# A change to a kernel

A Trainium2 kernel in raw Bass. Each change is traced through the code before it is run; then its result is given, and at the end why.

## The inputs

From the reference program:

~~~python
kernel_name = 'mk_xattn_ffn_d1_seqx_r8_f685d3'
~~~

The reference program's inputs, by name, type and shape:

~~~text
x: float32 [4, 256, 256]
ctx_512: float32 [4, 256, 64]
L0_xattn_Wq: float32 [64, 64]
L0_xattn_Wk: float32 [64, 64]
L0_xattn_gamma_raw: float32 []
L0_ffn_gate_w: float32 [8, 256]
L0_ffn_w1: float32 [8, 128, 256]
L0_ffn_w2: float32 [8, 256, 128]
L0_ffn_w3: float32 [8, 128, 256]
L0_ffn_ws1: float32 [128, 256]
L0_ffn_ws2: float32 [256, 128]
L0_ffn_ws3: float32 [128, 256]
~~~

## The kernel

This version passes the check below. Parts that the changes do not touch are left out, as marked.

~~~python
import concourse.bass as bass
from concourse import mybir
from contextlib import ExitStack
F32 = mybir.dt.float32
F32R = mybir.dt.float32r
ALU = mybir.AluOpType
ACT = mybir.ActivationFunctionType
P = 128
B = 4
N = 256
D = 256
DC = 64
HEADS = 4
T = N // P
KD = D // P
E = 8
INTER = 128
TOPK = int(N * 0.3)
SIM_SCALE = 1.0 / (float(DC // HEADS) ** 0.5 * HEADS)
# ... lines 20 to 30 stand in the diff
            return es.enter_context(nc.sbuf_tensor(name, shape, dt))
        def pb(name):
            return es.enter_context(nc.psum_tensor(name, [P, 512], F32))
        def sem(name):
            return es.enter_context(nc.semaphore(name))
        x_sb = sb("x_sb", [P, B, T, D])
        ctx_sb = sb("ctx_sb", [DC, B * N])
        wqk_sb = sb("wqk_sb", [DC, 2, DC])
        gamma_sb = sb("gamma_sb", [P, 1])
        gate_sb = sb("gate_sb", [P, KD, E])
        gate_r = sb("gate_r", [P, KD, 2, E], F32R)
        up_raw = sb("up_raw", [P, 1 + E, 2, KD, INTER])
        up_hi = sb("up_hi", [P, 1 + E, 2, KD, INTER], F32R)
        up_lo = sb("up_lo", [P, 1 + E, 2, KD, INTER], F32R)
        dn_raw = sb("dn_raw", [P, 1 + E, D])
        dn_hi = sb("dn_hi", [P, 1 + E, D], F32R)
        dn_lo = sb("dn_lo", [P, 1 + E, D], F32R)
        ident = sb("ident", [P, P])
# ... lines 49 to 54 stand in the diff
        g_quarter = sb("g_quarter", [P, 1])
        qkT = sb("qkT", [DC, 2, N])
# ... lines 57 to 62 stand in the diff
        mv1 = sb("mv1", [P, T, 2])
        var1 = sb("var1", [P, T])
        rs1 = sb("rs1", [P, T])
# ... lines 66 to 69 left out
        ln1 = sb("ln1", [P, T, N])
        base = sb("base", [P, T, N])
# ... lines 72 to 74 left out
        var2 = sb("var2", [P, T])
        rs2 = sb("rs2", [P, T])
        z = sb("z", [P, T, D])
# ... lines 78 to 83 stand in the diff
        rest = sb("rest", [P, T, E + FILL])
        lgd = sb("lgd", [P, T, E])
        ex = sb("ex", [P, T, E])
        exs = sb("exs", [P, T])
        exr = sb("exr", [P, T])
        chosen = sb("chosen", [P, T, E])
        exc = sb("exc", [P, T, E])
        comb = sb("comb", [P, T, E])
        comb_r = sb("comb_r", [P, T, 2, E], F32R)
        combT = sb("combT", [2 * E, N], F32R)
# ... lines 94 to 98 left out
        fin = [sb(f"fin{b}", [P, T, D]) for b in range(B)]
        ps_a = pb("ps_a")
        ps_b = pb("ps_b")
        ps_h = [pb("ps_h0"), pb("ps_h1")]
# ... lines 103 to 108 stand in the diff
        gate_in = sem("gate_in")
        w_in = [sem(f"w_in{s}") for s in range(SLOTS)]
        pool_self = sem("pool_self")
        act_self = sem("act_self")
# ... lines 113 to 124 stand in the diff
        sim_ready = sem("sim_ready")
# ... lines 126 to 131 stand in the diff
        maskT_ready = sem("maskT_ready")
        x1_ready = sem("x1_ready")
        stats2_ready = sem("stats2_ready")
# ... lines 135 to 144 left out
        combT_copied = sem("combT_copied")
# ... lines 146 to 153 left out
        down_done = sem("down_done")
        fin_ready = sem("fin_ready")
        out_done = sem("out_done")
# ... lines 157 to 168 stand in the diff
            for s in range(1, SLOTS):
                e = 2 * s - 2
# ... lines 171 to 176 stand in the diff
                sp.wait_ge(fin_ready, b + 1)
                sp.dma_start(out[b].rearrange("(t p) d -> p t d", p=P), fin[b][:, :, :]).then_inc(out_done, 16)
            sp.wait_ge(out_done, 16 * B)
        @block.gpsimd
        def _(pool):
            done = [0]
            def link(ins):
                done[0] += 1
# ... lines 185 to 192 stand in the diff
                pool.wait_ge(w_hi, 2 * s + 2)
                nc.gpsimd.tensor_tensor(dn_lo[:, a:z_], dn_raw[:, a:z_], dn_hi[:, a:z_].bitcast(F32),
                                        ALU.subtract).then_inc(w_lo, 1)
            def norm1(b):
                pool.wait_ge(stats1_ready, b + 1)
                link(nc.gpsimd.tensor_scalar(var1[:, :], mv1[:, :, 1], 1e-5, None, ALU.add))
                link(nc.gpsimd.tensor_tensor(rs1[:, :], var1[:, :], minus_half[:, :], ALU.pow))
                if b == 0:
                    pool.wait_ge(gamma_ready, 1)
                link(nc.gpsimd.tensor_scalar(c1[:, :], rs1[:, :], g_rest[:, 0:1], None, ALU.mult))
                nc.gpsimd.tensor_scalar(sc1[:, :], c1[:, :], 1.0, None, ALU.add)
                link(nc.gpsimd.tensor_tensor(mc1[:, :], mv1[:, :, 0], c1[:, :], ALU.mult))
                link(nc.gpsimd.tensor_scalar(bi1[:, :], mc1[:, :], -1.0, None, ALU.mult))
                for t in range(T):
# ... lines 207 to 212 stand in the diff
                                        ALU.mult, ALU.add).then_inc(sig_ready, 1)
            def add_masked(b):
                pool.wait_ge(masked_ready, T * (b + 1))
                nc.gpsimd.tensor_tensor(base[:, :, :], ln1[:, :, :], masked[:, :, :],
                                        ALU.add).then_inc(base_ready, 1)
            def norm2(b):
                pool.wait_ge(stats2_ready, b + 1)
                link(nc.gpsimd.tensor_scalar(var2[:, :], mv2[:, :, 1], 1e-5, None, ALU.add))
                nc.gpsimd.tensor_tensor(rs2[:, :], var2[:, :], minus_half[:, :], ALU.pow).then_inc(rs2_ready, 1)
            def exps(b):
                pool.wait_ge(lgd_ready, b + 1)
                nc.gpsimd.tensor_tensor(ex[:, :, :], euler[:, :, :], lgd[:, :, :], ALU.pow).then_inc(exp_ready, 1)
            def low_g(b, s):
                i = SLOTS * b + s
                w = N * len(experts_of(s))
# ... lines 228 to 272 stand in the diff
                act.wait_ge(w_in[s], 48)
                nc.scalar.activation(up_hi[:, a:z_], up_raw[:, a:z_], ACT.Copy).then_inc(w_hi, 1)
# ... lines 275 to 288 stand in the diff
                if b >= 2:
# ... lines 290 to 295 stand in the diff
                    act.wait_ge(spread_ready, 4 * b)
                nc.scalar.activation(combT[:, :], ps_a[0:2 * E, 0:N], ACT.Copy).then_inc(combT_copied, 1)
            def silu(b, s):
                i = SLOTS * b + s
                w = N * len(experts_of(s))
                act.wait_ge(h_ready, i + 1)
                if i >= 2:
                    act.wait_ge(prod_ready, i - 1)
                nc.scalar.activation(sil[i % 2][:, :w], ps_h[i % 2][:, :w], ACT.Silu).then_inc(silu_ready, 1)
            def high_g(b, s):
                i = SLOTS * b + s
                w = N * len(experts_of(s))
                if s == 0:
                    act.wait_ge(prod_ready, i + 1)
                else:
                    act.wait_ge(gc_ready, 4 * b + s)
                if i >= 3:
                    act.wait_ge(down_done, i - 2)
                nc.scalar.activation(g_hi[i % 3][:, :w], gc[i % 2][:, :w], ACT.Copy).then_inc(ghi_ready, 1)
            copy_qk(0)
# ... lines 316 to 341 stand in the diff
            def link(ins):
                done[0] += 1
                ins.then_inc(dve_self, 1)
                dve.wait_ge(dve_self, done[0])
            def stats(src, st, mv, ready):
                for t in range(T):
                    last = nc.vector.bn_stats(st[:, t, :], src[:, t, :])
                link(last)
                for t in range(T):
                    last = nc.vector.bn_aggr(mv[:, t, :], st[:, t, :])
                last.then_inc(ready, 1)
            def norm1(b):
                dve.wait_ge(x_in[b], 16)
# ... lines 355 to 384 stand in the diff
                if b >= 2:
                    dve.wait_ge(fin_ready, b - 1)
                nc.vector.tensor_tensor(x1[b % 2][:, :, :], base[:, :, :],
                                        ps_a[:, :].rearrange("p (t n) -> p t n", t=T), ALU.add).then_inc(x1_ready, 1)
                dve.wait_ge(x1_ready, b + 1)
                stats(x1[b % 2], st2, mv2, stats2_ready)
            def norm2(b):
                dve.wait_ge(rs2_ready, b + 1)
                dve.wait_ge(stats2_ready, b + 1)
                for t in range(T):
                    nc.vector.tensor_scalar(z[:, t, :], x1[b % 2][:, t, :], mv2[:, t, 0:1], rs2[:, t:t + 1],
                                            ALU.subtract, ALU.mult).then_inc(z_ready, 1)
            def low_z(b):
                dve.wait_ge(zhi_ready, b + 1)
                nc.vector.tensor_tensor(z_lo[b % 2][:, :, :], ps_b[:, :].rearrange("p (k n) -> p k n", k=KD),
                                        z_hi[b % 2][:, :, :].bitcast(F32), ALU.subtract).then_inc(zlo_ready, 1)
            def route_a(b):
                dve.wait_ge(logits_ready, b + 1)
                link(nc.vector.tensor_copy(lgp[:, :, :, :],
                                           ps_a[:, 0:T * 2 * E].rearrange("p (t a e) -> p t a e", t=T, a=2)))
                link(nc.vector.tensor_tensor(lgx[:, :, 0:E], lgp[:, :, 0, :], lgp[:, :, 1, :], ALU.add))
                for t in range(T):
                    last = nc.vector.max(lg8[:, t, :], lgx[:, t, 0:E])
                link(last)
                nc.vector.tensor_copy(take[:, :, 0:2], lg8[:, :, 0:2]).then_inc(dve_self, 1)
# ... lines 410 to 412 left out
                nc.vector.tensor_tensor(lgd[:, :, :], lgx[:, :, 0:E], lg8[:, :, 0:1].broadcast_to([P, T, E]),
                                        ALU.subtract).then_inc(lgd_ready, 1)
                dve.wait_ge(dve_self, done[0])
                for t in range(T):
                    last = nc.vector.match_replace(out=rest[:, t, :], in_to_replace=take[:, t, :],
                                                   in_values=lgx[:, t, :], imm_value=LOWEST)
                link(last)
                link(nc.vector.tensor_tensor(chosen[:, :, :], lgx[:, :, 0:E], rest[:, :, 0:E], ALU.not_equal))
            def route_b(b):
                dve.wait_ge(exp_ready, b + 1)
                nc.vector.tensor_reduce(exs[:, :], ex[:, :, :], axis=mybir.AxisListType.X, op=ALU.add)\
                    .then_inc(dve_self, 1)
                done[0] += 1
                nc.vector.tensor_tensor(exc[:, :, :], ex[:, :, :], chosen[:, :, :], ALU.mult)
                dve.wait_ge(dve_self, done[0])
                link(nc.vector.reciprocal(exr[:, :], exs[:, :]))
                link(nc.vector.tensor_tensor(comb[:, :, :], exc[:, :, :],
                                             exr[:, :].unsqueeze(2).broadcast_to([P, T, E]), ALU.mult))
                link(nc.vector.tensor_copy(comb_r[:, :, 0, :], comb[:, :, :]))
                nc.vector.tensor_tensor(comb_r[:, :, 1, :], comb[:, :, :], comb_r[:, :, 0, :].bitcast(F32),
                                        ALU.subtract).then_inc(comb_ready, 1)
            def gate_values(b, s):
                i = SLOTS * b + s
                w = N * len(experts_of(s))
                dve.wait_ge(silu_ready, i + 1)
                dve.wait_ge(u_ready, i + 1)
                if i >= 2:
                    dve.wait_ge(glo_ready, i - 1)
                if s == 0:
                    nc.vector.tensor_tensor(gc[i % 2][:, :w], sil[i % 2][:, :w], ps_u[i % 2][:, :w],
                                            ALU.mult).then_inc(prod_ready, 1)
                else:
                    nc.vector.tensor_tensor(prod[:, :w], sil[i % 2][:, :w], ps_u[i % 2][:, :w],
                                            ALU.mult).then_inc(prod_ready, 1)
                    dve.wait_ge(prod_ready, i + 1)
                    dve.wait_ge(spread_ready, 4 * b + s)
                    nc.vector.tensor_tensor(gc[i % 2][:, :w], prod[:, :w], ps_c[:, :w],
                                            ALU.mult).then_inc(gc_ready, 1)
            def residual2(b):
                dve.wait_ge(down_done, SLOTS * (b + 1))
# ... lines 453 to 464 stand in the diff
            residual1(0)
            norm2(0)
            low_z(0)
            dve.wait_ge(consts_ready, 1)
# ... lines 469 to 519 stand in the diff
                        last = nc.tensor.transpose(ps_a[:, j * N + t * P:j * N + (t + 1) * P],
                                                   masked[:, t, j * P:(j + 1) * P], ident[:, :])
                last.then_inc(maskT_ready, 1)
            def transpose_z(b):
                pe.wait_ge(tanh_ready, b + 1)
                for t in range(T):
                    pe.wait_ge(z_ready, T * b + t + 1)
                    for k in range(KD):
                        last = nc.tensor.transpose(ps_b[:, k * N + t * P:k * N + (t + 1) * P],
                                                   z[:, t, k * P:(k + 1) * P], ident[:, :])
                last.then_inc(zT_ready, 1)
            def logits(b):
                pe.wait_ge(zhi_ready, b + 1)
                if b == 0:
# ... lines 534 to 548 stand in the diff
                for t in range(T):
                    last = nc.tensor.transpose(ps_a[0:2 * E, t * P:(t + 1) * P],
                                               comb_r[:, t, :, :].rearrange("p a e -> p (a e)").bitcast(F32),
                                               ident[:, :])
                last.then_inc(combT_ready, 1)
            def up(b, s):
# ... lines 555 to 561 stand in the diff
                for a, (bank, ready) in enumerate(((ps_h, h_ready), (ps_u, u_ready))):
                    for n, e in enumerate(experts_of(s)):
                        dst = bank[i % 2][:, n * N:(n + 1) * N]
                        m = 0
                        for w, zz in ((up_hi, z_hi), (up_lo, z_hi), (up_hi, z_lo)):
                            for k in range(KD):
                                last = nc.tensor.matmul(dst, w[:, e, a, k, :], zz[b % 2][:, k, :],
                                                        start=(m == 0), stop=(m == 3 * KD - 1))
                                m += 1
                    last.then_inc(ready, 1)
            def spread(b, s):
# ... lines 573 to 579 stand in the diff
                    last = nc.tensor.matmul(ps_c[:, n * N:(n + 1) * N], pick_r[:, 2 * s - 2 + n, :], combT[:, :],
                                            start=True, stop=True)
                last.then_inc(spread_ready, 1)
            def down(b, s):
                i = SLOTS * b + s
                if s == 0 and b >= 1:
                    pe.wait_ge(fin_ready, b)
                pe.wait_ge(ghi_ready, i + 1)
                pe.wait_ge(glo_ready, i + 1)
                for n, e in enumerate(experts_of(s)):
                    for t in range(T):
                        tok = slice(n * N + t * P, n * N + (t + 1) * P)
                        for m, (g, w) in enumerate(((g_hi, dn_hi), (g_hi, dn_lo), (g_lo, dn_hi))):
                            last = nc.tensor.matmul(ps_y[:, t * D:(t + 1) * D], g[i % 3][:, tok], w[:, e, :],
                                                    start=(s == 0 and t == 0 and m == 0),
                                                    stop=(s == SLOTS - 1 and n == 1 and m == 2),
                                                    skip_group_check=True)
# ... lines 597 to 626 stand in the diff
    from concourse.bass_utils import run_bass_kernel_spmd
    f = {k: np.asarray(v) for k, v in inputs.items()}
    def up_layout(w):
        e = w.shape[0]
        return w.transpose(2, 0, 1).reshape(KD, P, e, INTER).transpose(1, 2, 0, 3)
# ... lines 632 to 639 stand in the diff
        "w3t": up_layout(f["L0_ffn_w3"]),
        "w2t": f["L0_ffn_w2"].transpose(2, 0, 1),
        "ws1t": up_layout(f["L0_ffn_ws1"][None])[:, 0],
        "ws3t": up_layout(f["L0_ffn_ws3"][None])[:, 0],
        "ws2t": f["L0_ffn_ws2"].T,
    }
    arrays = {f"in_{k}": np.ascontiguousarray(v) for k, v in arrays.items()}
# ... lines 647 to 649 left out
    args.append(nc.dram_tensor("out_x", (B, N, D), F32, kind="ExternalOutput").ap())
    attention_ffn(nc, *args)
    r = run_bass_kernel_spmd(nc, [arrays], core_ids=[0])
    return r.results[0]["out_x"]
~~~

## The check

Each version is built for the chip and then run in the instruction-level simulator with its race detector on. The run must end, and the outputs must be finite and agree with the reference within bounds. A version can fail by a data race, a semaphore race, a deadlock, NaN or inf, wrong values, a read of memory that it has not written, or a refusal by the build. The simulator fills memory that was never written with NaN and refuses most reads of bytes that still belong to an earlier tile.

## Change 1, to the kernel above

~~~diff
--- before.py
+++ after.py
@@ -20,11 +20,15 @@
 LOWEST = -3.0e38
 ROUNDS = (TOPK + 7) // 8
 KTH = (TOPK - 1) % 8
+WINDOW = 16
+AIM = TOPK - WINDOW // 2 - 1
+FIRST_PIVOT = 0.6
+DENSITY = 105.0
 FILL = 6
 SLOTS = 1 + E // 2
 def experts_of(slot):
     return [0] if slot == 0 else [2 * slot - 1, 2 * slot]
-def attention_ffn(nc, x, ctxT, wqT, wkT, gamma, gateT, w1t, w3t, w2t, ws1t, ws3t, ws2t, out):
+def attention_ffn(nc, x, ctxT, wqkT, gamma, gateT, w1t, w3t, w2t, ws1t, ws3t, ws2t, out):
     es = ExitStack()
     with es:
         def sb(name, shape, dt=F32):
@@ -49,6 +53,9 @@
         pick = sb("pick", [2 * E, E, P])
         pick_r = sb("pick_r", [2 * E, E, P], F32R)
         minus_half = sb("minus_half", [P, T])
+        plus_half = sb("plus_half", [P, T])
+        ones = sb("ones", [P, 1])
+        above = sb("above", [P, T, WINDOW])
         euler = sb("euler", [P, T, E])
         g_tanh = sb("g_tanh", [P, 1])
         g_rest = sb("g_rest", [P, 1])
@@ -57,6 +64,20 @@
         scores = sb("scores", [P, T, N])
         left = sb("left", [P, T, N])
         top8 = sb("top8", [P, T, 8])
+        st0 = sb("st0", [P, T, 6])
+        mv0 = sb("mv0", [P, T, 2])
+        dev = sb("dev", [P, T])
+        step = sb("step", [P, T])
+        pivot = [sb(f"pivot{i}", [P, T]) for i in range(3)]
+        delta = sb("delta", [P, T])
+        count = sb("count", [P, T])
+        over = sb("over", [P, T, N])
+        near = sb("near", [P, T, WINDOW])
+        place = sb("place", [P, T, WINDOW])
+        hit = sb("hit", [P, 1])
+        hits = sb("hits", [1, 1], mybir.dt.int32)
+        kth_pick = sb("kth_pick", [P, T, WINDOW])
+        kth = sb("kth", [P, T])
         sig = sb("sig", [P, T, N])
         masked = sb("masked", [P, T, N])
         st1 = sb("st1", [P, T, 6])
@@ -78,6 +99,7 @@
         z_hi = [sb(f"z_hi{i}", [P, KD, N], F32R) for i in range(2)]
         z_lo = [sb(f"z_lo{i}", [P, KD, N], F32R) for i in range(2)]
         lgx = sb("lgx", [P, T, E + FILL])
+        lgT = sb("lgT", [2 * E, N])
         lgp = sb("lgp", [P, T, 2, E])
         lg8 = sb("lg8", [P, T, 8])
         take = sb("take", [P, T, 8])
@@ -103,6 +125,7 @@
         ps_u = [pb("ps_u0"), pb("ps_u1")]
         ps_c = pb("ps_c")
         ps_y = pb("ps_y")
+        ctx0_in = sem("ctx0_in")
         ctx_in = sem("ctx_in")
         x_in = [sem(f"x_in{b}") for b in range(B)]
         gamma_in = sem("gamma_in")
@@ -113,12 +136,15 @@
         dve_self = sem("dve_self")
         ident_ready = sem("ident_ready")
         pick_ready = sem("pick_ready")
+        pick_rounded = sem("pick_rounded")
         consts_ready = sem("consts_ready")
+        above_ready = sem("above_ready")
         gamma_tanh = sem("gamma_tanh")
         gamma_ready = sem("gamma_ready")
         gate_hi = sem("gate_hi")
         gate_ready = sem("gate_ready")
         w_hi = sem("w_hi")
+        w_lo0 = sem("w_lo0")
         w_lo = sem("w_lo")
         qk_ready = sem("qk_ready")
         qk_copied = sem("qk_copied")
@@ -126,6 +152,14 @@
         sim_copied = sem("sim_copied")
         tanh_ready = sem("tanh_ready")
         sig_ready = sem("sig_ready")
+        stats0_ready = sem("stats0_ready")
+        step_ready = sem("step_ready")
+        pivot_ready = sem("pivot_ready")
+        hit_ready = sem("hit_ready")
+        hits_ready = sem("hits_ready")
+        fallback = [sem(f"fallback{b}") for b in range(B)]
+        lgT_ready = sem("lgT_ready")
+        lgT_copied = sem("lgT_copied")
         stats1_ready = sem("stats1_ready")
         base_ready = sem("base_ready")
         masked_ready = sem("masked_ready")
@@ -157,12 +191,9 @@
         block = es.enter_context(nc.Block())
         @block.sync
         def _(sp):
-            sp.dma_start(ctx_sb[:, :], ctxT).then_inc(ctx_in, 16)
-            sp.dma_start(wqk_sb[:, 0, :], wqT).then_inc(ctx_in, 16)
-            sp.dma_start(wqk_sb[:, 1, :], wkT).then_inc(ctx_in, 16)
+            sp.dma_start(wqk_sb[:, :, :], wqkT).then_inc(ctx0_in, 16)
+            sp.dma_start(ctx_sb[:, 0:N], ctxT[:, 0:N]).then_inc(ctx0_in, 16)
             sp.dma_start(x_sb[:, 0, :, :], x[0].rearrange("(t p) d -> p t d", p=P)).then_inc(x_in[0], 16)
-            sp.dma_start(gamma_sb[:, :], gamma.partition_broadcast(P)).then_inc(gamma_in, 16)
-            sp.dma_start(gate_sb[:, :, :], gateT).then_inc(gate_in, 16)
             sp.dma_start(up_raw[:, 0, 0, :, :], ws1t).then_inc(w_in[0], 16)
             sp.dma_start(up_raw[:, 0, 1, :, :], ws3t).then_inc(w_in[0], 16)
             sp.dma_start(dn_raw[:, 0, :], ws2t).then_inc(w_in[0], 16)
@@ -171,6 +202,8 @@
                 sp.dma_start(up_raw[:, 1 + e:3 + e, 0, :, :], w1t[:, e:e + 2, :, :]).then_inc(w_in[s], 16)
                 sp.dma_start(up_raw[:, 1 + e:3 + e, 1, :, :], w3t[:, e:e + 2, :, :]).then_inc(w_in[s], 16)
                 sp.dma_start(dn_raw[:, 1 + e:3 + e, :], w2t[:, e:e + 2, :]).then_inc(w_in[s], 16)
+                if s == 1:
+                    sp.dma_start(ctx_sb[:, N:], ctxT[:, N:]).then_inc(ctx_in, 16)
             for b in range(1, B):
                 sp.dma_start(x_sb[:, b, :, :], x[b].rearrange("(t p) d -> p t d", p=P)).then_inc(x_in[b], 16)
             for b in range(B):
@@ -185,8 +218,7 @@
                 ins.then_inc(pool_self, 1)
                 pool.wait_ge(pool_self, done[0])
             def lower_parts(s):
-                ps = experts_of(s)
-                a, z_ = ps[0], ps[-1] + 1
+                a, z_ = 2 * s - 1, 2 * s + 1
                 pool.wait_ge(w_hi, 2 * s + 1)
                 nc.gpsimd.tensor_tensor(up_lo[:, a:z_], up_raw[:, a:z_], up_hi[:, a:z_].bitcast(F32),
                                         ALU.subtract).then_inc(w_lo, 1)
@@ -207,6 +239,10 @@
                     last = nc.gpsimd.tensor_scalar(ln1[:, t, :], x_sb[:, b, t, :], sc1[:, t:t + 1],
                                                    bi1[:, t:t + 1], ALU.mult, ALU.add)
                 link(last)
+            def deviation(b):
+                pool.wait_ge(stats0_ready, b + 1)
+                link(nc.gpsimd.tensor_tensor(dev[:, :], mv0[:, :, 1], plus_half[:, :], ALU.pow))
+                nc.gpsimd.tensor_scalar(step[:, :], dev[:, :], 1.0 / DENSITY, None, ALU.mult).then_inc(step_ready, 1)
             def sigmoid(b):
                 pool.wait_ge(tanh_ready, b + 1)
                 nc.gpsimd.tensor_scalar(sig[:, :, :], sig[:, :, :], g_quarter[:, 0:1], g_quarter[:, 0:1],
@@ -228,45 +264,61 @@
                 pool.wait_ge(ghi_ready, i + 1)
                 nc.gpsimd.tensor_tensor(g_lo[i % 3][:, :w], gc[i % 2][:, :w], g_hi[i % 3][:, :w].bitcast(F32),
                                         ALU.subtract).then_inc(glo_ready, 1)
+            nc.gpsimd.memset(plus_half[:, :], 0.5)
+            nc.gpsimd.memset(minus_half[:, :], -0.5)
             nc.gpsimd.memset(ident[:, :], 0.0).then_inc(ident_ready, 1)
             pool.wait_ge(ident_ready, 1)
             nc.gpsimd.affine_select(out=ident[:, :], in_=ident[:, :], compare_op=ALU.not_equal, fill=1.0, base=0,
                                     pattern=[[-1, P]], channel_multiplier=1).then_inc(ident_ready, 1)
-            nc.gpsimd.memset(minus_half[:, :], -0.5)
+            nc.gpsimd.memset(ones[:, :], 1.0)
+            nc.gpsimd.iota(above[:, :, :], pattern=[[0, T], [-1, WINDOW]], base=TOPK - 1, channel_multiplier=0,
+                           allow_small_or_imprecise_dtypes=True).then_inc(above_ready, 1)
             nc.gpsimd.memset(euler[:, :, :], 2.718281828459045)
             nc.gpsimd.memset(lgx[:, :, :], LOWEST)
             nc.gpsimd.memset(take[:, :, :], LOWEST).then_inc(consts_ready, 1)
-            pool.wait_ge(consts_ready, 1)
+            deviation(0)
+            norm1(0)
+            sigmoid(0)
+            lower_parts(1)
             link(nc.gpsimd.memset(pick[:, :, :], 0.0))
             for half in range(2):
-                link(nc.gpsimd.affine_select(out=pick[:, :, :], in_=pick[:, :, :], compare_op=ALU.not_equal, fill=1.0,
-                                             base=-E * half, pattern=[[-1, E], [0, P]], channel_multiplier=1))
-            nc.gpsimd.tensor_copy(pick_r[:, :, :], pick[:, :, :]).then_inc(pick_ready, 1)
-            norm1(0)
-            lower_parts(0)
-            sigmoid(0)
-            for s in range(1, SLOTS):
-                lower_parts(s)
+                last = nc.gpsimd.affine_select(out=pick[:, :, :], in_=pick[:, :, :], compare_op=ALU.not_equal,
+                                               fill=1.0, base=-E * half, pattern=[[-1, E], [0, P]],
+                                               channel_multiplier=1)
+                if half == 0:
+                    link(last)
+            last.then_inc(pick_ready, 1)
+            lower_parts(2)
             add_masked(0)
             norm2(0)
+            lower_parts(3)
             exps(0)
+            lower_parts(4)
             for b in range(B):
                 low_g(b, 0)
+                if b == 0:
+                    sigmoid(1)
+                    deviation(1)
                 if b + 1 < B:
                     norm1(b + 1)
                 low_g(b, 1)
-                if b + 1 < B:
-                    sigmoid(b + 1)
                 low_g(b, 2)
+                if b + 1 < B:
+                    add_masked(b + 1)
                 low_g(b, 3)
+                if b + 1 < B:
+                    norm2(b + 1)
                 low_g(b, 4)
                 if b + 1 < B:
-                    add_masked(b + 1)
-                    norm2(b + 1)
                     exps(b + 1)
+                if b + 2 < B:
+                    sigmoid(b + 2)
+                    deviation(b + 2)
         @block.scalar
         def _(act):
             nc.scalar.preload_act_table(ACT.Silu)
+            act.dma_start(gamma_sb[:, :], gamma.partition_broadcast(P)).then_inc(gamma_in, 16)
+            act.dma_start(gate_sb[:, :, :], gateT).then_inc(gate_in, 16)
             def upper_parts(s):
                 ps = experts_of(s)
                 a, z_ = ps[0], ps[-1] + 1
@@ -275,14 +327,16 @@
                 nc.scalar.activation(dn_hi[:, a:z_], dn_raw[:, a:z_], ACT.Copy).then_inc(w_hi, 1)
             def copy_qk(b):
                 act.wait_ge(qk_ready, b + 1)
-                nc.scalar.activation(qkT[:, :, :], ps_b[0:DC, :].rearrange("p (a n) -> p a n", a=2),
-                                     ACT.Copy).then_inc(qk_copied, 1)
+                for a in range(2):
+                    nc.scalar.activation(qkT[:, a, :], ps_b[a * DC:(a + 1) * DC, 0:N], ACT.Copy)\
+                        .then_inc(qk_copied, 1)
             def copy_scores(b):
-                act.wait_ge(sim_ready, b + 1)
                 v = ps_b[:, :].rearrange("p (t n) -> p t n", t=T)
                 if b >= 1:
                     act.wait_ge(masked_ready, T * b)
-                nc.scalar.activation(scores[:, :, :], v, ACT.Copy).then_inc(sim_copied, 1)
+                for t in range(T):
+                    act.wait_ge(sim_ready, b + 1)
+                    nc.scalar.activation(scores[:, t, :], v[:, t, :], ACT.Copy).then_inc(sim_copied, 1)
                 nc.scalar.activation(sig[:, :, :], v, ACT.Tanh, scale=SIM_SCALE / 2).then_inc(tanh_ready, 1)
             def high_z(b):
                 act.wait_ge(zT_ready, b + 1)
@@ -290,6 +344,9 @@
                     act.wait_ge(u_ready, SLOTS * (b - 1))
                 nc.scalar.activation(z_hi[b % 2][:, :, :], ps_b[:, :].rearrange("p (k n) -> p k n", k=KD),
                                      ACT.Copy).then_inc(zhi_ready, 1)
+            def copy_logits(b):
+                act.wait_ge(lgT_ready, b + 1)
+                nc.scalar.activation(lgT[:, :], ps_a[0:2 * E, 0:N], ACT.Copy).then_inc(lgT_copied, 1)
             def copy_combT(b):
                 act.wait_ge(combT_ready, b + 1)
                 if b >= 1:
@@ -316,26 +373,36 @@
             copy_scores(0)
             act.wait_ge(gamma_in, 16)
             nc.scalar.activation(g_tanh[:, :], gamma_sb[:, :], ACT.Tanh, scale=0.5).then_inc(gamma_tanh, 1)
+            for s in range(SLOTS):
+                upper_parts(s)
             act.wait_ge(gate_in, 16)
             nc.scalar.activation(gate_r[:, :, 0, :], gate_sb[:, :, :], ACT.Copy).then_inc(gate_hi, 1)
-            for s in range(SLOTS):
-                upper_parts(s)
+            act.wait_ge(pick_ready, 1)
+            nc.scalar.activation(pick_r[:, :, :], pick[:, :, :], ACT.Copy).then_inc(pick_rounded, 1)
             high_z(0)
+            copy_logits(0)
+            copy_qk(1)
             for b in range(B):
                 silu(b, 0)
                 high_g(b, 0)
-                if b + 1 < B:
-                    copy_qk(b + 1)
+                if b == 0:
+                    copy_scores(1)
                 silu(b, 1)
-                if b + 1 < B:
-                    copy_scores(b + 1)
                 copy_combT(b)
                 high_g(b, 1)
-                for s in range(2, SLOTS):
-                    silu(b, s)
-                    high_g(b, s)
+                silu(b, 2)
+                high_g(b, 2)
+                silu(b, 3)
+                high_g(b, 3)
                 if b + 1 < B:
                     high_z(b + 1)
+                silu(b, 4)
+                if b + 1 < B:
+                    copy_logits(b + 1)
+                high_g(b, 4)
+                if b + 2 < B:
+                    copy_qk(b + 2)
+                    copy_scores(b + 2)
         @block.vector
         def _(dve):
             done = [0]
@@ -355,30 +422,91 @@
                 if b >= 1:
                     dve.wait_ge(base_ready, b)
                 stats(x_sb[:, b], st1, mv1, stats1_ready)
-            def topk(b, first, last_):
-                if first == 0:
-                    dve.wait_ge(sim_copied, b + 1)
-                for r in range(first, last_):
-                    for t in range(T):
+            def above_pivot(b, n):
+                for t in range(T):
+                    last = nc.vector.tensor_scalar(over[:, t, :], scores[:, t, :], pivot[n][:, t:t + 1], 0.0,
+                                                   ALU.is_gt, ALU.add, accum_out=count[:, t:t + 1])
+                return last
+            def score_stats(b):
+                for t in range(T):
+                    dve.wait_ge(sim_copied, T * b + t + 1)
+                    last = nc.vector.bn_stats(st0[:, t, :], scores[:, t, :])
+                link(last)
+                for t in range(T):
+                    last = nc.vector.bn_aggr(mv0[:, t, :], st0[:, t, :])
+                last.then_inc(stats0_ready, 1)
+            def find_pivot(b):
+                dve.wait_ge(stats0_ready, b + 1)
+                dve.wait_ge(step_ready, b + 1)
+                link(nc.vector.scalar_tensor_tensor(pivot[0][:, :], dev[:, :], FIRST_PIVOT, mv0[:, :, 0],
+                                                    ALU.mult, ALU.add))
+                for n in range(2):
+                    link(above_pivot(b, n))
+                    link(nc.vector.scalar_tensor_tensor(delta[:, :], count[:, :], float(AIM), step[:, :],
+                                                        ALU.subtract, ALU.mult))
+                    link(nc.vector.tensor_tensor(pivot[n + 1][:, :], pivot[n][:, :], delta[:, :], ALU.add))
+            def drop_above(b):
+                link(above_pivot(b, 2))
+                link(nc.vector.scalar_tensor_tensor(left[:, :, :], over[:, :, :], LOWEST, scores[:, :, :],
+                                                    ALU.mult, ALU.add))
+            def take_near(b):
+                for t in range(T):
+                    nc.vector.max(near[:, t, 0:8], left[:, t, :]).then_inc(dve_self, 1)
+                    done[0] += 1
+                for t in range(T):
+                    dve.wait_ge(dve_self, done[0] - 1)
+                    nc.vector.match_replace(out=left[:, t, :], in_to_replace=near[:, t, 0:8],
+                                            in_values=left[:, t, :], imm_value=LOWEST).then_inc(dve_self, 1)
+                    done[0] += 1
+                for t in range(T):
+                    dve.wait_ge(dve_self, done[0] - 1 + t)
+                    last = nc.vector.max(near[:, t, 8:16], left[:, t, :])
+                dve.wait_ge(above_ready, 1)
+                link(nc.vector.tensor_tensor(place[:, :, :], above[:, :, :],
+                                             count[:, :].unsqueeze(2).broadcast_to([P, T, WINDOW]), ALU.is_equal))
+                if b >= 1:
+                    dve.wait_ge(hits_ready, b)
+                nc.vector.tensor_reduce(hit[:, :], place[:, :, :], axis=mybir.AxisListType.XY, op=ALU.add)\
+                    .then_inc(hit_ready, 1)
+                last = nc.vector.tensor_tensor(kth_pick[:, :, :], near[:, :, :], place[:, :, :], ALU.mult)
+                link(last)
+                link(nc.vector.tensor_reduce(kth[:, :], kth_pick[:, :, :], axis=mybir.AxisListType.X, op=ALU.add))
+            def check_hits(b):
+                dve.wait_ge(hits_ready, b + 1)
+                link(nc.vector.tensor_copy(hits[:, :], ps_a[0:1, 0:1]))
+                all_hits = dve.value_load(hits[0:1, 0:1], min_val=0, max_val=N)
+                with dve.If(all_hits < N):
+                    n = 0
+                    for r in range(ROUNDS):
                         src = scores if r == 0 else left
-                        if r > 0:
-                            dve.wait_ge(dve_self, done[0] - T + 1)
-                        nc.vector.max(top8[:, t, :], src[:, t, :]).then_inc(dve_self, 1)
-                        done[0] += 1
-                    if r == ROUNDS - 1:
-                        break
-                    for t in range(T):
-                        src = scores if r == 0 else left
-                        dve.wait_ge(dve_self, done[0] - T + 1)
-                        nc.vector.match_replace(out=left[:, t, :], in_to_replace=top8[:, t, :],
-                                                in_values=src[:, t, :], imm_value=LOWEST).then_inc(dve_self, 1)
-                        done[0] += 1
+                        for t in range(T):
+                            if r > 0:
+                                dve.wait_ge(fallback[b], n - 1)
+                            nc.vector.max(top8[:, t, :], src[:, t, :]).then_inc(fallback[b], 1)
+                            n += 1
+                        if r == ROUNDS - 1:
+                            break
+                        for t in range(T):
+                            dve.wait_ge(fallback[b], n - 1)
+                            nc.vector.match_replace(out=left[:, t, :], in_to_replace=top8[:, t, :],
+                                                    in_values=src[:, t, :], imm_value=LOWEST)\
+                                .then_inc(fallback[b], 1)
+                            n += 1
+                    dve.wait_ge(fallback[b], n)
+                    nc.vector.tensor_copy(kth[:, :], top8[:, :, KTH]).then_inc(fallback[b], 1)
+                    dve.wait_ge(fallback[b], n + 1)
             def mask(b):
                 dve.wait_ge(sig_ready, b + 1)
-                dve.wait_ge(dve_self, done[0])
-                for t in range(T):
-                    nc.vector.scalar_tensor_tensor(masked[:, t, :], scores[:, t, :], top8[:, t, KTH:KTH + 1],
+                for t in range(T):
+                    nc.vector.scalar_tensor_tensor(masked[:, t, :], scores[:, t, :], kth[:, t:t + 1],
                                                    sig[:, t, :], ALU.is_ge, ALU.mult).then_inc(masked_ready, 1)
+            def lower_parts0():
+                dve.wait_ge(w_hi, 1)
+                nc.vector.tensor_tensor(up_lo[:, 0], up_raw[:, 0], up_hi[:, 0].bitcast(F32),
+                                        ALU.subtract).then_inc(w_lo0, 1)
+                dve.wait_ge(w_hi, 2)
+                nc.vector.tensor_tensor(dn_lo[:, 0], dn_raw[:, 0], dn_hi[:, 0].bitcast(F32),
+                                        ALU.subtract).then_inc(w_lo0, 1)
             def residual1(b):
                 dve.wait_ge(maskT_ready, b + 1)
                 dve.wait_ge(base_ready, b + 1)
@@ -453,12 +581,17 @@
                 nc.vector.tensor_tensor(fin[b][:, :, :], x1[b % 2][:, :, :],
                                         ps_y[:, :].rearrange("p (t d) -> p t d", t=T), ALU.add).then_inc(fin_ready, 1)
             norm1(0)
+            score_stats(0)
             dve.wait_ge(gamma_tanh, 1)
             nc.vector.tensor_scalar(g_rest[:, :], g_tanh[:, :], -0.5, 0.5, ALU.mult, ALU.add)
             nc.vector.tensor_scalar(g_quarter[:, :], g_tanh[:, :], 0.125, 0.125, ALU.mult, ALU.add)\
                 .then_inc(gamma_ready, 1)
-            topk(0, 0, ROUNDS)
+            find_pivot(0)
+            drop_above(0)
+            take_near(0)
+            check_hits(0)
             mask(0)
+            lower_parts0()
             dve.wait_ge(gate_hi, 1)
             nc.vector.tensor_tensor(gate_r[:, :, 1, :], gate_sb[:, :, :], gate_r[:, :, 0, :].bitcast(F32),
                                     ALU.subtract).then_inc(gate_ready, 1)
@@ -469,51 +602,63 @@
             route_a(0)
             for b in range(B):
                 gate_values(b, 0)
-                route_b(b)
+                if b == 0:
+                    route_b(0)
+                    score_stats(1)
                 if b + 1 < B:
                     norm1(b + 1)
+                if b == 0:
+                    find_pivot(1)
+                if b >= 1:
+                    residual2(b - 1)
+                if b + 1 < B:
+                    drop_above(b + 1)
                 gate_values(b, 1)
                 if b + 1 < B:
-                    topk(b + 1, 0, 3)
+                    take_near(b + 1)
                 gate_values(b, 2)
                 if b + 1 < B:
-                    topk(b + 1, 3, 6)
+                    check_hits(b + 1)
+                    mask(b + 1)
                 gate_values(b, 3)
                 if b + 1 < B:
-                    topk(b + 1, 6, 9)
-                gate_values(b, 4)
-                if b + 1 < B:
-                    topk(b + 1, 9, ROUNDS)
-                    mask(b + 1)
                     residual1(b + 1)
                     norm2(b + 1)
                     low_z(b + 1)
-                    residual2(b)
+                gate_values(b, 4)
+                if b + 1 < B:
                     route_a(b + 1)
-                else:
-                    residual2(b)
+                if b + 2 < B:
+                    score_stats(b + 2)
+                if b + 1 < B:
+                    route_b(b + 1)
+                if b + 2 < B:
+                    find_pivot(b + 2)
+            residual2(B - 1)
         @block.tensor
         def _(pe):
             def project(b):
                 if b == 0:
-                    pe.wait_ge(ctx_in, 48)
+                    pe.wait_ge(ctx0_in, 32)
                 else:
+                    pe.wait_ge(ctx_in, 16)
                     pe.wait_ge(zlo_ready, b)
-                for a in range(2):
-                    last = nc.tensor.matmul(ps_b[0:DC, a * N:(a + 1) * N], wqk_sb[:, a, :],
-                                            ctx_sb[:, b * N:(b + 1) * N], start=True, stop=True)
-                last.then_inc(qk_ready, 1)
+                nc.tensor.matmul(ps_b[:, 0:N], wqk_sb[:, :, :].rearrange("p a c -> p (a c)"),
+                                 ctx_sb[:, b * N:(b + 1) * N], start=True, stop=True).then_inc(qk_ready, 1)
             def similar(b):
-                pe.wait_ge(qk_copied, b + 1)
+                pe.wait_ge(qk_copied, 2 * b + 2)
                 for t in range(T):
                     last = nc.tensor.matmul(ps_b[:, t * N:(t + 1) * N], qkT[:, 0, t * P:(t + 1) * P], qkT[:, 1, :],
                                             start=True, stop=True)
                 last.then_inc(sim_ready, 1)
+            def sum_hits(b):
+                if b >= 1:
+                    pe.wait_ge(combT_copied, b)
+                pe.wait_ge(ident_ready, 2)
+                pe.wait_ge(above_ready, 1)
+                pe.wait_ge(hit_ready, b + 1)
+                nc.tensor.matmul(ps_a[0:1, 0:1], ones[:, :], hit[:, :], start=True, stop=True).then_inc(hits_ready, 1)
             def transpose_masked(b):
-                if b == 0:
-                    pe.wait_ge(ident_ready, 2)
-                else:
-                    pe.wait_ge(combT_copied, b)
                 for t in range(T):
                     pe.wait_ge(masked_ready, T * b + t + 1)
                     for j in range(T):
@@ -534,15 +679,18 @@
                     pe.wait_ge(gate_ready, 1)
                 pe.wait_ge(zlo_ready, b + 1)
                 pe.wait_ge(x1_ready, b + 1)
-                for t in range(T):
-                    n = 0
-                    for zz in (z_hi, z_lo):
-                        for k in range(KD):
-                            last = nc.tensor.matmul(ps_a[:, t * 2 * E:(t + 1) * 2 * E],
-                                                    zz[b % 2][:, k, t * P:(t + 1) * P],
-                                                    gate_r[:, k, :, :].rearrange("p a e -> p (a e)"),
-                                                    start=(n == 0), stop=(n == 2 * KD - 1))
-                            n += 1
+                n = 0
+                for zz in (z_hi, z_lo):
+                    for k in range(KD):
+                        last = nc.tensor.matmul(ps_a[0:2 * E, 0:N], gate_r[:, k, :, :].rearrange("p a e -> p (a e)"),
+                                                zz[b % 2][:, k, :], start=(n == 0), stop=(n == 2 * KD - 1))
+                        n += 1
+                last.then_inc(lgT_ready, 1)
+            def transpose_logits(b):
+                pe.wait_ge(lgT_copied, b + 1)
+                for t in range(T):
+                    last = nc.tensor.transpose(ps_a[:, t * 2 * E:(t + 1) * 2 * E], lgT[:, t * P:(t + 1) * P],
+                                               ident[0:2 * E, 0:2 * E])
                 last.then_inc(logits_ready, 1)
             def transpose_comb(b):
                 pe.wait_ge(comb_ready, b + 1)
@@ -555,7 +703,10 @@
                 i = SLOTS * b + s
                 if b == 0:
                     pe.wait_ge(w_hi, 2 * s + 2)
-                    pe.wait_ge(w_lo, 2 * s + 2)
+                    if s == 0:
+                        pe.wait_ge(w_lo0, 2)
+                    else:
+                        pe.wait_ge(w_lo, 2 * s)
                 if i >= 2:
                     pe.wait_ge(silu_ready, i - 1)
                     pe.wait_ge(prod_ready, i - 1)
@@ -573,7 +724,7 @@
                 if s == 1:
                     pe.wait_ge(combT_copied, b + 1)
                 if b == 0 and s == 1:
-                    pe.wait_ge(pick_ready, 1)
+                    pe.wait_ge(pick_rounded, 1)
                 if b > 0 or s > 1:
                     pe.wait_ge(gc_ready, 4 * b + s - 1)
                 for n in range(2):
@@ -597,30 +748,46 @@
                 last.then_inc(down_done, 1)
             project(0)
             similar(0)
+            sum_hits(0)
             transpose_masked(0)
             transpose_z(0)
             logits(0)
+            project(1)
+            transpose_logits(0)
             for b in range(B):
                 up(b, 0)
-                if b + 1 < B:
-                    project(b + 1)
+                if b == 0:
+                    similar(1)
+                else:
+                    down(b - 1, 4)
                 up(b, 1)
-                if b + 1 < B:
-                    similar(b + 1)
                 transpose_comb(b)
                 spread(b, 1)
-                for s in range(2, SLOTS):
-                    up(b, s)
-                    down(b, s - 2)
-                    spread(b, s)
+                up(b, 2)
+                down(b, 0)
+                spread(b, 2)
+                if b + 1 < B:
+                    sum_hits(b + 1)
+                up(b, 3)
+                down(b, 1)
+                spread(b, 3)
                 if b + 1 < B:
                     transpose_masked(b + 1)
-                down(b, SLOTS - 2)
+                up(b, 4)
+                spread(b, 4)
                 if b + 1 < B:
                     transpose_z(b + 1)
-                down(b, SLOTS - 1)
+                down(b, 2)
                 if b + 1 < B:
                     logits(b + 1)
+                if b + 2 < B:
+                    project(b + 2)
+                down(b, 3)
+                if b + 1 < B:
+                    transpose_logits(b + 1)
+                if b + 2 < B:
+                    similar(b + 2)
+            down(B - 1, 4)
 def kernel(**inputs):
     import numpy as np
     import concourse.bacc as bacc
@@ -632,8 +799,7 @@
     arrays = {
         "x": f["x"],
         "ctxT": f["ctx_512"].transpose(2, 0, 1).reshape(DC, B * N),
-        "wqT": f["L0_xattn_Wq"].T,
-        "wkT": f["L0_xattn_Wk"].T,
+        "wqkT": np.stack([f["L0_xattn_Wq"].T, f["L0_xattn_Wk"].T], axis=1),
         "gamma": f["L0_xattn_gamma_raw"].reshape(1),
         "gateT": f["L0_ffn_gate_w"].T.reshape(KD, P, E).transpose(1, 0, 2),
         "w1t": up_layout(f["L0_ffn_w1"]),
~~~

### Trace

1. Hunks in order.
- Constants `WINDOW`, `AIM` (76 - 8 - 1 = 67), `DENSITY`; Wq and Wk arrive as one `wqkT`.
- New tiles: `plus_half`, `ones`, `above`, `st0` to `kth`, `lgT`. New semaphores, including `fallback[b]`.
- SP: two DMAs on `ctx0_in`, the rest of ctx on `ctx_in`. Gamma and gate move to the ACT queue.
- Pool: new memset order, `deviation`, reordered loop; slot 0 low parts go to DVE under `w_lo0`.
- ACT: `copy_qk` in two halves, `copy_scores` per t, `copy_logits`, `pick_r` rounding.
- DVE: ten-round top-k becomes a pivot search with a conditional fallback.
- PE: one projection matmul, `sum_hits` in `ps_a`, transposed logits, new order.
- Host: stacked `wqkT`.

2. Inputs and projection. `wqk_sb[:, :, :]` and `ctx_sb[:, 0:N]` each add 16 to `ctx0_in`; `pe.wait_ge(ctx0_in, 32)` needs both in full. Later batches wait `ctx_in` 16, which has a single DMA. The matmul has K=64, M=128, N=256, so 1 KiB of one bank. ACT reads `ps_b[a * DC:(a + 1) * DC, 0:N]` into 64 partitions of `qkT`; the start partitions 0 and 64 suit. `similar(b)` waits `qk_copied` 2b+2, that is 2, 4, 6, 8, matching two increments a batch.

3. Is Pool's removed `pool.wait_ge(consts_ready, 1)` missed? `plus_half` and `minus_half` are now set before the ident memset, and `pool.wait_ge(ident_ready, 1)` follows them. `euler` is read by `exps(0)` after `lgd_ready`, and DVE reaches that only past `dve.wait_ge(consts_ready, 1)`. `ones` precedes the iota that increments `above_ready`; each Q7 core takes its instructions in turn, so all eight finishing the iota covers the memset. PE waits `above_ready` 1. `pick` is linked between its two selects and ACT waits `pick_ready`.

4. Selection arithmetic. `count` holds the scores above the pivot; `left` sinks those by -3e38, finite. `near[j]` has sorted rank count+j; the wanted rank is 75, and `above[j]` = 75 - j equals `count` at exactly that j for counts 60 to 75. `near*place` is finite even at LOWEST, so `kth` is exact. `hit` is 0 to 2 per partition and the sum reaches 256 = N only when every row hits. A miss goes to the fallback.

5. Waits inside `take_near`. With done = d: the maxes make d+2; the replaces wait d+1 and d+2, making d+4; the second maxes wait d+3 and d+4. The linked `place` comes after them in the strict FIFO, before `kth_pick` reads `near`. `kth` is linked, so the wait removed from `mask` is covered. `hit` is overwritten only after `hits_ready` b, past the previous matmul's read.

6. Fallback counts. Round 0: n=2 after the maxes; replaces wait 1 and 2, n=4. Round 1: maxes wait 3 and 4; replaces wait 5 and 6. Round 9 ends with maxes only; the copy waits n, then n+1 is waited. `fallback[b]` is touched nowhere else and `dve_self` is not touched inside the If, so `done` stays right on either path. Only DVE runs the branch, and no other engine waits on `fallback`.

7. `ps_a` ownership. `sum_hits(b)` waits `combT_copied` b; `check_hits` reads cell (0,0) with a link before `mask`, and `transpose_masked` waits `masked_ready`. `residual1` gives `x1_ready`, which `logits` waits on; `copy_logits` gives `lgT_copied`; the transpose gives `logits_ready`; DVE's copy precedes `comb_ready`, then `combT_copied`. A single chain, no two engines at once. The [16, 256] logits transpose back to the old (t, a, e) columns, K=16 with `ident[0:16, 0:16]`.

8. `ps_b` ownership. `project(1)` waits `zlo_ready` 1, so ACT's and DVE's z reads are over. `similar(1)` waits both qk copies. `transpose_z(1)` waits `tanh_ready` 2, ACT's last read of the scores. `project(2)` waits `zlo_ready` 2. Ordered throughout.

9. Deadlock, b=0. PE runs `up(0,0)` and `similar(1)` (`qk_copied` 4 from ACT's pre-loop `copy_qk(1)`). ACT's `silu`, `high_g`, `copy_scores(1)` (`masked_ready` 2) feed DVE's `score_stats(1)`; Pool does `sigmoid(1)`, `deviation(1)`, and `find_pivot(1)` gets `step_ready` 2. `take_near(1)` follows `gate_values(0,1)`; `sum_hits(1)` stands on PE after `spread(0,2)`, whose need is `gc_ready` 1, already issued. `check_hits(1)` and `mask(1)` follow; `transpose_masked(1)` is after `spread(0,3)`, needing `gc_ready` 2. Pool's `add_masked(1)` is after `low_g(0,2)`, its `norm2(1)` after `low_g(0,3)`.

10. Second half of b=0. Could `low_z(1)`, placed before `gate_values(0,4)`, form a cycle? It needs `high_z(1)`, placed before `silu(0,4)`, and `transpose_z(1)`, placed after `spread(0,4)`, which needs `gc_ready` 3 from `gate_values(0,3)`. All are earlier. `logits(1)`, `project(2)`, `down(0,3)` (`glo_ready` 4), then `transpose_logits(1)` on `copy_logits(1)`. ACT's `high_g(0,4)` needs `gc_ready` 4 and `down_done` 2; `copy_qk(2)` then frees `similar(2)`, and `score_stats(2)` follows. `route_b(1)` needs `exps(1)`, before Pool's `deviation(2)`. No cycle.

11. Middle and last trip. b=1: `residual2(0)` needs `down_done` 5; `down(0,4)` sits right after `up(1,0)` and needs `ghi_ready` and `glo_ready` 5, issued last trip. `down(1,0)` waits `fin_ready` 1. `residual1(2)` waits `fin_ready` 1 before reusing `x1[0]`. b=3: no look-ahead remains; `down(3,4)` brings `down_done` to 20 for `residual2(3)`.

12. Reuse. `scores` and `sig` are rewritten after `masked_ready` T*b. `masked` is rewritten after `norm1` waited `base_ready` and `residual1` waited `maskT_ready`. `dev` and `step` are rewritten after `stats0_ready`, which DVE issues past the previous linked `find_pivot`. `lgT` is rewritten after `lgT_ready`, behind the earlier transposes; the Trainium skill's TensorE page says matmuls start and complete in program order.

13. Slot 0 weights: DVE waits `w_hi` 1, then 2; PE waits `w_lo0` 2; other slots wait `w_lo` 2s, for s=1 the value 2 and s=4 the value 8. PSUM still has eight banks, and the added SBUF is a few tiles of at most 2 KiB.

14. Weighing. No fault is established. The riskiest new access is the conditional rewrite of `left`, `top8` and `kth` on DVE after `value_load`, closed by the link on `hits` and `dve.wait_ge(fallback[b], n + 1)`. What remains is builder behaviour for `value_load`, the If and `accum_out`, and a possible ordering slip in left-out lines. The forecast is a pass.

Verdict before the run: it passes the check (chance of passing: 82 in 100).

### Result

The version passed the check.

## Why change 1 passed

A near version failed with a data race:

~~~text
PsumBankConflict: PSUM bank conflict (core 0): Activation READ(ps_b) and the earlier PE WRITE(ps_b) both use PSUM bank 1, partitions 0-31, and nothing orders them: the earlier instruction is PE instruction #3 and engine Activation is only synchronized with PE instructions through #2.
Prior Instruction I-1415 :  PE Matmult out=[dt.float32@ps_b_set+256:[[512, 128], [1, 256]]] in=[dt.float32@qkT_set+256:[[512, 64], [1, 256]], dt.float32@qkT_set+128:[[512, 64], [1, 128]]] start_tensor_calc=True stop_tensor_calc=True tile_size=(64, 128) tile_position=(0, 0)  update:S[sim_ready]++1
[cut]
~~~

From that version to this one:

~~~diff
--- before.py
+++ after.py
@@ -336,5 +336,5 @@
                     act.wait_ge(masked_ready, T * b)
                 for t in range(T):
-                    act.wait_ge(sim_ready, T * b + t + 1)
+                    act.wait_ge(sim_ready, b + 1)
                     nc.scalar.activation(scores[:, t, :], v[:, t, :], ACT.Copy).then_inc(sim_copied, 1)
                 nc.scalar.activation(sig[:, :, :], v, ACT.Tanh, scale=SIM_SCALE / 2).then_inc(tanh_ready, 1)
@@ -649,6 +649,7 @@
                 pe.wait_ge(qk_copied, 2 * b + 2)
                 for t in range(T):
-                    nc.tensor.matmul(ps_b[:, t * N:(t + 1) * N], qkT[:, 0, t * P:(t + 1) * P], qkT[:, 1, :],
-                                     start=True, stop=True).then_inc(sim_ready, 1)
+                    last = nc.tensor.matmul(ps_b[:, t * N:(t + 1) * N], qkT[:, 0, t * P:(t + 1) * P], qkT[:, 1, :],
+                                            start=True, stop=True)
+                last.then_inc(sim_ready, 1)
             def sum_hits(b):
                 if b >= 1:
~~~

The place shown to break is the per-t `copy_scores` against `similar` within one batch. Each half of the scores takes 256 fp32 columns, so both halves share the one 2 KiB bank of `ps_b`. Splitting the ACT copy by t invites a start on half 0 while PE still writes half 1.

The passing code prevents it. `last.then_inc(sim_ready, 1)` stands after the t loop, and `act.wait_ge(sim_ready, b + 1)` comes before each copy, so ACT reads only after both matmuls. One increment suffices: the Trainium skill's TensorE page says matmuls complete in program order.

The near version incremented after each matmul and waited `T * b + t + 1`, which is 1 for b=0, t=0. Its message shows the gap: the write at `ps_b_set+256`, from `qkT_set+128`, is the t=1 matmul, PE instruction #3, while Activation is synchronized only through #2. The reader is likely the t=0 copy; the shown part does not give its columns.

The deciding rule comes from the message and the PSUM page together: two engines on the same bank and 32-partition quadrant must be ordered even at disjoint columns. The page says the chip raises `PSUM_COLLISION`; the near version on a chip is not run.

The trace in hindsight. Step 8 reached the right bank but not the deciding pair: it checks `qk_copied`, `zlo_ready` and `tanh_ready`, and says "Ordered throughout" without testing `sim_ready` between the two matmuls and the two copies. The conclusion is right, but its evidence omits the wait that the near version made too weak. Step 14 names the fallback rewrite as the riskiest access, while the demonstrated risk was this one.



The result settles for the simulator that the build accepts `value_load`, the If and `accum_out`, and that no left-out line caused a failure in this run. Whether the fallback branch was taken is not shown. Step 14's doubts about the builder and left-out lines were guesses.

To carry over. When one PSUM read is split into per-slice reads, check that the wait before the first slice covers the other engine's last write to the whole bank and quadrant, not just to that slice's columns.
